# A change to a kernel

A Trainium2 kernel in Tile for eight cores. Each change is traced through the code before it is run; then its result is given, and at the end why.

## The inputs

From the reference program:

~~~python
kernel_name = 'mk_cond_resid_d2_seqx_r2_6880ef'
~~~

The reference program's inputs, by name, type and shape, before any split over the cores:

~~~text
x: bfloat16 [2, 2048, 512]
cond_1024: bfloat16 [2, 512]
L0_cond_W1: bfloat16 [512, 512]
L0_cond_b1: bfloat16 [512]
L0_cond_W2: bfloat16 [512, 512]
L0_cond_b2: bfloat16 [512]
L1_cond_W_z: bfloat16 [512, 512]
L1_cond_U_z: bfloat16 [512, 512]
L1_cond_C_z: bfloat16 [512, 512]
L1_cond_b_z: bfloat16 [512]
L1_cond_W_r: bfloat16 [512, 512]
L1_cond_U_r: bfloat16 [512, 512]
L1_cond_C_r: bfloat16 [512, 512]
L1_cond_b_r: bfloat16 [512]
L1_cond_W: bfloat16 [512, 512]
L1_cond_U: bfloat16 [512, 512]
L1_cond_C: bfloat16 [512, 512]
L1_cond_b: bfloat16 [512]
~~~

## The kernel

This version passes the check below.

~~~python
from concourse import mybir, bass
from concourse.libnrt import PhysicalAddress, get_dma_mask_from_physical, logical_to_physical_core_id
from concourse.masks import make_identity
AF = mybir.ActivationFunctionType
ALU = mybir.AluOpType
F32 = mybir.dt.float32
F16 = mybir.dt.float16
B16 = mybir.dt.bfloat16
GROUPS = [list(range(8))]
NSWEEP = 8
L = 4
def input_shard_spec():
    return {}
def _to_rank0(arm):
    rank = arm.logical % 8
    dst = logical_to_physical_core_id(arm.logical - rank, arm.node_id_4)
    mask = get_dma_mask_from_physical(arm.pa.phys, dst)
    return rank, PhysicalAddress.from_phys(dst, node_id=arm.node_id_4), mask
def kernel(tc, ins, outs):
    nc = tc.nc
    out = outs[0]
    pid = nc.partition_id()
    with tc.sbuf_pool(name="const", bufs=1) as cp, tc.sbuf_pool(name="work", bufs=3) as wp, tc.psum_pool(
        name="ps", bufs=1
    ) as pp:
        def bank(i, shape, dt=F32):
            return pp.tile(shape, dt, name=f"bank{i}", tag=f"b{i}")
        warm = cp.tile([128, 1], F32, name="warm")
        nc.vector.memset(warm[:], 0.0)
        nc.scalar.activation(warm[:], warm[:], AF.Sigmoid)
        ident = cp.tile([128, 128], B16, name="ident")
        make_identity(nc, ident[:])
        w1 = cp.tile([128, 4, 512], B16, name="w1")
        w2 = cp.tile([128, 4, 512], B16, name="w2")
        nc.sync.dma_start(out=w1[:], in_=ins["L0_cond_W1"].rearrange("(o p) i -> p o i", p=128))
        cond = cp.tile([2, 512], B16, name="cond")
        nc.scalar.dma_start(out=cond[:], in_=ins["cond_1024"][:, :])
        bias_names = ["L0_cond_b1", "L0_cond_b2", "L1_cond_b_r", "L1_cond_b", "L1_cond_b_z"]
        braw = cp.tile([20, 128], B16, name="braw")
        for i, n in enumerate(bias_names):
            nc.scalar.dma_start(out=braw[4 * i : 4 * i + 4, :], in_=ins[n].rearrange("(m p) -> m p", p=128))
        nc.sync.dma_start(out=w2[:], in_=ins["L0_cond_W2"].rearrange("(o p) i -> p o i", p=128))
        xs = cp.tile([128, 4, 512], B16, name="xs")
        idx = (pid % 2) * 4 + pid // 2
        xv = ins["x"].rearrange("b (q p j) f -> (b q) p (j f)", q=4, p=128)
        nc.sync.dma_start(out=xs[:].rearrange("p j f -> p (j f)"), in_=xv[bass.ds(idx, 1), :, :].rearrange("a p f -> (a p) f"))
        W, U, CC = {}, {}, {}
        suffix = {"r": "_r", "h": "", "z": "_z"}
        for g in ("z", "h", "r"):
            s = suffix[g]
            W[g] = cp.tile([128, 4, 512], B16, name=f"W{g}")
            CC[g] = cp.tile([128, 4, 512], B16, name=f"C{g}")
            U[g] = cp.tile([128, 4, 512], B16, name=f"U{g}")
            nc.sync.dma_start(out=CC[g][:], in_=ins[f"L1_cond_C{s}"].rearrange("(k p) m -> p k m", p=128))
            nc.sync.dma_start(out=W[g][:], in_=ins[f"L1_cond_W{s}"].rearrange("(k p) m -> p k m", p=128))
        for g in ("r", "z", "h"):
            nc.sync.dma_start(out=U[g][:], in_=ins[f"L1_cond_U{suffix[g]}"].rearrange("(k p) m -> p k m", p=128))
        ps = bank(6, [128, 512], B16)
        for k in range(4):
            nc.tensor.transpose(ps[:, 2 * k : 2 * k + 2], cond[:, k * 128 : (k + 1) * 128], ident[:2, :2])
        nc.tensor.transpose(ps[:, 8:28], braw[:], ident[:20, :20])
        cT = cp.tile([128, 4, 2], B16, name="cT")
        bT = cp.tile([128, 5, 4], F32, name="bT")
        nc.vector.tensor_copy(cT[:].rearrange("p a b -> p (a b)"), ps[:, 0:8])
        nc.vector.tensor_copy(bT[:].rearrange("p a b -> p (a b)"), ps[:, 8:28])
        def transposed(w, nm, bi):
            wt = cp.tile([128, 4, 512], B16, name=nm)
            for i in range(4):
                p_ = bank(bi[i % 2], [128, 512], B16)
                for o in range(4):
                    nc.tensor.transpose(p_[:, o * 128 : (o + 1) * 128], w[:, o, i * 128 : (i + 1) * 128], ident[:])
                if i % 2:
                    nc.vector.tensor_copy(wt[:, i, :], p_[:])
                else:
                    nc.scalar.copy(wt[:, i, :], p_[:])
            return wt
        def small_mm(wt, rhs, p_):
            for m in range(4):
                for k in range(4):
                    nc.tensor.matmul(p_[:, 2 * m : 2 * m + 2], wt[:, k, m * 128 : (m + 1) * 128], rhs[:, k, :], start=(k == 0), stop=(k == 3))
        def biased(p_, row, nm):
            o = cp.tile([128, 4, 2], F32, name=nm)
            nc.vector.tensor_tensor(o[:], p_[:].rearrange("p (m b) -> p m b", b=2), bT[:, row, :].unsqueeze(2).to_broadcast([128, 4, 2]), op=ALU.add)
            return o
        bsel = pid % 2
        with tc.high_priority():
            w1T = transposed(w1, "w1T", (0, 1))
            p_ = bank(7, [128, 8])
            small_mm(w1T, cT, p_)
            hpre = biased(p_, 0, "hpre")
            hsg = cp.tile([128, 4, 2], F32, name="hsg")
            nc.scalar.activation(hsg[:], hpre[:], AF.Sigmoid)
            h1 = cp.tile([128, 4, 2], B16, name="h1")
            nc.vector.tensor_mul(h1[:], hsg[:], hpre[:])
            w2T = transposed(w2, "w2T", (2, 3))
            p_ = bank(7, [128, 8])
            small_mm(w2T, h1, p_)
            gpre = biased(p_, 1, "gpre")
            gate2 = cp.tile([128, 4, 2], F32, name="gate2")
            nc.scalar.activation(gate2[:], gpre[:], AF.Sigmoid)
            nc.vector.tensor_scalar_add(gate2[:], gate2[:], 2.0)
            gme = cp.tile([128, 4], F32, name="gme")
            nc.vector.tensor_copy(gme[:].unsqueeze(2), gate2[:, :, bass.ds(bsel, 1)])
        x1f = cp.tile([128, 4, 4, 128], F32, name="x1f")
        x1b = cp.tile([128, 4, 512], B16, name="x1b")
        xps = []
        for m in range(4):
            p_ = bank((4, 5, 6, 0)[m], [128, 512], B16)
            xps.append(p_)
            for j in range(4):
                nc.tensor.transpose(p_[:, j * 128 : (j + 1) * 128], xs[:, j, m * 128 : (m + 1) * 128], ident[:])
            if m % 2:
                nc.vector.tensor_scalar(x1b[:, m, :], p_[:], gme[:, m : m + 1], None, op0=ALU.mult)
            else:
                nc.scalar.activation(x1b[:, m, :], p_[:], AF.Copy, scale=gme[:, m : m + 1])
        vme, P = {}, {}
        nb = 0
        for g in ("z", "h", "r"):
            p_ = bank(7, [128, 8])
            small_mm(CC[g], cT, p_)
            v2 = biased(p_, {"r": 2, "h": 3, "z": 4}[g], f"v2{g}")
            vme[g] = cp.tile([128, 4], F32, name=f"vme{g}")
            nc.vector.tensor_copy(vme[g][:].unsqueeze(2), v2[:, :, bass.ds(bsel, 1)])
            P[g] = cp.tile([128, 4, 2, 4, 64], B16, name=f"P{g}")
            for m in range(4):
                p_ = bank((1, 2, 3)[nb % 3], [128, 512])
                nb += 1
                for k in range(4):
                    nc.tensor.matmul(p_[:], W[g][:, k, m * 128 : (m + 1) * 128], x1b[:, k, :], start=(k == 0), stop=(k == 3))
                dst = P[g][:, :, :, m, :]
                src = p_[:].rearrange("p (j s c) -> p j s c", j=4, s=2)
                if m % 2:
                    nc.vector.tensor_scalar(dst, src, vme[g][:, m : m + 1], None, op0=ALU.add)
                else:
                    nc.scalar.activation(dst, src, AF.Identity, bias=vme[g][:, m : m + 1])
            if g == "z":
                for m in range(4):
                    nc.vector.tensor_scalar(x1f[:, :, m, :], xps[m][:].rearrange("p (j t) -> p j t", j=4), gme[:, m : m + 1], None, op0=ALU.mult)
        S = [[cp.tile([128, 4, 66], F16, name=f"S{s}{i}") for i in range(2)] for s in range(2)]
        Ax = [cp.tile([128, 4, 66], F16, name=f"Ax{s}") for s in range(2)]
        Bx = [cp.tile([128, 4, 66], F32, name=f"Bx{s}") for s in range(2)]
        for s in range(2):
            nc.gpsimd.memset(Ax[s][:], 0.0)
            nc.gpsimd.memset(Bx[s][:], 0.0)
        carr = [cp.tile([128, 10, 4], F16, name=f"carr{k}") for k in range(NSWEEP - 2)]
        csend = [cp.tile([128, 4], F16, name=f"csend{k}") for k in range(NSWEEP - 2)]
        for t in carr:
            nc.gpsimd.memset(t[:, 0:2, :], 0.0)
        every = cp.tile([128, 8, 4, 512], B16, name="every")
        nc.gpsimd.memset(every[:], 0.0)
        ycast = cp.tile([128, 4, 4, 128], B16, name="ycast")
        yt = cp.tile([128, 4, 512], B16, name="yt")
        NCAR = len(carr)
        def scan(s, nxt):
            if s == 1:
                nc.vector.tensor_copy(Bx[1][:, :, 0:1], S[0][nxt][:, :, 64:65])
            nc.vector.tensor_tensor_scan(
                S[s][nxt][:].rearrange("p m c -> p (m c)"),
                Ax[s][:].rearrange("p m c -> p (m c)"),
                Bx[s][:].rearrange("p m c -> p (m c)"),
                0.0,
                op0=ALU.mult,
                op1=ALU.add,
            )
        with tc.collective(
            replica_groups=GROUPS, shared_outs=[t[:, 2:10, :] for t in carr] + [every[:]], sems=NCAR + 4
        ) as cc:
            def send_carry(sw, nxt):
                if sw < NCAR:
                    nc.gpsimd.tensor_copy(csend[sw][:].unsqueeze(2), S[1][nxt][:, :, 64:65])
                    inc = cc.remote_dma_broadcast_einops(carr[sw][:, 2:10, :], csend[sw][:], remote_sem=cc.sems[sw], repeat="R p f -> S p R f")
                    cc.wait_inc(cc.sems[sw], inc, acquire=[carr[sw][:, 2:10, :]])
            for s in range(2):
                z = cp.tile([128, 4, 256], F16, name=f"iz{s}")
                zc = cp.tile([128, 4, 256], F16, name=f"izc{s}")
                hh = cp.tile([128, 4, 256], F16, name=f"ih{s}")
                zh = cp.tile([128, 4, 256], F16, name=f"izh{s}")
                nc.scalar.activation(z[:], P["z"][:, :, s].rearrange("p j m c -> p j (m c)"), AF.Sigmoid)
                nc.vector.tensor_scalar(zc[:], z[:], -1.0, 1.0, op0=ALU.mult, op1=ALU.add)
                nc.scalar.activation(hh[:], P["h"][:, :, s].rearrange("p j m c -> p j (m c)"), AF.Tanh)
                nc.vector.tensor_mul(zh[:], z[:], hh[:])
                a2 = cp.tile([128, 2, 256], F16, name=f"ia{s}")
                nc.gpsimd.tensor_mul(a2[:, 0], zc[:, 0], zc[:, 1])
                nc.gpsimd.tensor_mul(a2[:, 1], zc[:, 2], zc[:, 3])
                nc.gpsimd.tensor_mul(
                    Ax[s][:, :, 1:65],
                    a2[:, 0].rearrange("p (m c) -> p m c", m=4),
                    a2[:, 1].rearrange("p (m c) -> p m c", m=4),
                )
                prev = zh[:, 0]
                for j in range(1, 4):
                    t1 = wp.tile([128, 256], F16, name=f"it{s}")
                    nc.vector.tensor_mul(t1[:], zc[:, j], prev)
                    if j < 3:
                        t2 = wp.tile([128, 256], F16, name=f"iu{s}")
                        nc.vector.tensor_add(t2[:], t1[:], zh[:, j])
                        prev = t2[:]
                    else:
                        nc.vector.tensor_add(
                            Bx[s][:, :, 1:65],
                            t1[:].rearrange("p (m c) -> p m c", m=4),
                            zh[:, j].rearrange("p (m c) -> p m c", m=4),
                        )
                scan(s, 1)
            send_carry(0, 1)
            def mm(p_, g, rhs, with_p):
                if with_p is not None:
                    nc.tensor.matmul(p_[:].rearrange("p m c -> p (m c)"), ident[:], with_p.rearrange("p m c -> p (m c)"), start=True, stop=False)
                for m in range(4):
                    for k in range(4):
                        nc.tensor.matmul(
                            p_[:, m, :], U[g][:, k, m * 128 : (m + 1) * 128], rhs[:, k, :],
                            start=(with_p is None and k == 0), stop=(k == 3 and (m == 3 or with_p is None)),
                        )
            def wt(nm, dt=F16):
                return wp.tile([128, 4, 64], dt, name=nm)
            def emit_piece(j):
                p_ = bank(6 + j % 2, [128, 512], B16)
                for m in range(4):
                    nc.tensor.transpose(p_[:, m * 128 : (m + 1) * 128], ycast[:, j, m, :], ident[:])
                nc.scalar.copy(yt[:, j, :], p_[:])
            with tc.manual_schedule(engines={mybir.EngineType.PE}):
                for sw in range(1, NSWEEP):
                    last = sw == NSWEEP - 1
                    cur, nxt = sw % 2, (sw + 1) % 2
                    st = [S[s][cur][:, :, 0:64] for s in range(2)]
                    A = [None, None]
                    tl = [{}, {}]
                    for j in range(L):
                        def stage_r(s):
                            pr = bank(3 * s, [128, 4, 64])
                            mm(pr, "r", st[s], P["r"][:, j, s])
                            r = wt(f"r{s}")
                            nc.scalar.activation(r[:], pr[:], AF.Sigmoid)
                            rp = wt(f"rp{s}")
                            nc.vector.tensor_mul(rp[:], r[:], st[s])
                            tl[s]["rp"] = rp
                        def stage_z(s):
                            pz = bank(3 * s + 1, [128, 4, 64])
                            mm(pz, "z", st[s], None)
                            za = wt(f"za{s}", F32)
                            nc.vector.tensor_add(za[:], pz[:], P["z"][:, j, s])
                            zc, z = wt(f"zc{s}"), wt(f"z{s}")
                            nc.scalar.activation(zc[:], za[:], AF.Sigmoid, scale=-1.0)
                            nc.scalar.activation(z[:], za[:], AF.Sigmoid)
                            u = wt(f"u{s}")
                            nc.vector.tensor_mul(u[:], zc[:], st[s])
                            tl[s].update(z=z, zc=zc, u=u)
                            if last:
                                return
                            if j == 0:
                                A[s] = zc[:]
                            elif j < L - 1:
                                An = wt(f"A{s}")
                                nc.gpsimd.tensor_mul(An[:], A[s], zc[:])
                                A[s] = An[:]
                            else:
                                nc.gpsimd.tensor_mul(Ax[s][:, :, 1:65], A[s], zc[:])
                                t_ = wt(f"t{s}")
                                nc.gpsimd.tensor_mul(t_[:], Ax[s][:, :, 1:65], S[s][cur][:, :, 0:64])
                                ut = wt(f"ut{s}")
                                nc.gpsimd.tensor_sub(ut[:], u[:], t_[:])
                                tl[s]["ut"] = ut
                        def stage_h(s):
                            ph = bank(3 * s + 2, [128, 4, 64])
                            mm(ph, "h", tl[s]["rp"], P["h"][:, j, s])
                            hh = wt(f"hh{s}")
                            nc.scalar.activation(hh[:], ph[:], AF.Tanh)
                            zh = wt(f"zh{s}")
                            nc.vector.tensor_mul(zh[:], tl[s]["z"][:], hh[:])
                            if not last and j == L - 1:
                                nc.vector.tensor_add(Bx[s][:, :, 1:65], tl[s]["ut"][:], zh[:])
                                if s == 0:
                                    nc.gpsimd.tensor_copy(
                                        Bx[0][:, :, 0:1].rearrange("p m o -> p (m o)"),
                                        carr[sw - 1][:, bass.ds(pid, 1), :].rearrange("p o m -> p (o m)"),
                                    )
                                scan(s, nxt)
                                if s == 1:
                                    send_carry(sw, nxt)
                                return
                            pn = wt(f"pn{s}")
                            nc.vector.tensor_add(pn[:], tl[s]["u"][:], zh[:])
                            st[s] = pn[:]
                            if last:
                                sl = slice(s * 64, (s + 1) * 64)
                                nc.vector.tensor_add(ycast[:, j, :, sl], x1f[:, j, :, sl], pn[:])
                        stage_r(0)
                        stage_z(0)
                        stage_r(1)
                        if last and j > 0:
                            emit_piece(j - 1)
                        stage_h(0)
                        stage_z(1)
                        stage_h(1)
                emit_piece(3)
            order = [(j, r) for j in range(4) for r in range(8)]
            for arm in tc.SwitchCoreId([mybir.EngineType.Pool], n=128):
                rank, pa, mask = _to_rank0(arm)
                if rank == 0:
                    cc.wait_entry_barrier(synchronizes=[every[:]])
                    for j in range(4):
                        total = 0
                        for src in range(1, 8):
                            phys = logical_to_physical_core_id(arm.logical + src, arm.node_id_4)
                            total += bin(get_dma_mask_from_physical(phys, arm.pa.phys)).count("1")
                        cc.wait_inc(cc.sems[NCAR + j], total, acquire=[every[:, 1:8, j, :]])
                else:
                    for j in range(4):
                        cc.remote_dma(
                            every[:, rank, j, :], yt[:, j, :], remote_sem=cc.sems[NCAR + j],
                            pid=pa.pnc, routing_id=pa.rid, dma_engine_mask=mask,
                        )
        ov = out.rearrange("b (q p j) f -> b q p j f", q=4, p=128)
        for j in range(4):
            nc.sync.dma_start(out=ov[0, 0, :, j, :], in_=yt[:, j, :])
            ev = every[:, :, j, :].rearrange("p (q b) f -> p q b f", b=2)
            nc.sync.dma_start(out=ov[0, 1:4, :, j, :].rearrange("q p f -> p q f"), in_=ev[:, 1:4, 0, :])
            nc.scalar.dma_start(out=ov[1, :, :, j, :].rearrange("q p f -> p q f"), in_=ev[:, :, 1, :])
~~~

## The check

Each version is built for the chip and then run in the instruction-level simulator with its race detector on. The run must end, and the outputs must be finite and agree with the reference within bounds. A version can fail by a data race, a semaphore race, a deadlock, NaN or inf, wrong values, a read of memory that it has not written, or a refusal by the build. The simulator fills memory that was never written with NaN and refuses most reads of bytes that still belong to an earlier tile. Tile gives a tile its slot at its first write; tiles of one tag take their slots in the order in which the code first writes them, while other ready work may be reordered; a deadlock over slots is found when the kernel is built. The race detector takes semaphore waits and drains, with what follows from them, as order. Queue order serves between TensorE's matmuls and transposes, except in the row-tile case below; on another engine it does not order a compute instruction's write after an earlier compute instruction's read, whatever the distance. It also counts as data races, when nothing orders them, two engines on one PSUM bank and 32-partition quadrant, reads included; two matmuls from different row tiles of one tiling mode into one bank and quadrant; and two Pool instructions in which different Q7 cores both read or both write the same 16 partitions, the cores being counted from each operand's start partition. A wait on an engine's compute instruction covers its earlier compute instructions. Most reads of SBUF or PSUM bytes last written under another tensor's name are refused, padding included.

## Change 1, to the kernel above

~~~diff
--- before.py
+++ after.py
@@ -136,7 +136,11 @@
             if g == "z":
                 for m in range(4):
                     nc.vector.tensor_scalar(x1f[:, :, m, :], xps[m][:].rearrange("p (j t) -> p j t", j=4), gme[:, m : m + 1], None, op0=ALU.mult)
-        S = [[cp.tile([128, 4, 66], F16, name=f"S{s}{i}") for i in range(2)] for s in range(2)]
+        S = [[cp.tile([128, 266], F16, name=f"S{s}{i}") for i in range(2)] for s in range(2)]
+        def starts(s, i):
+            return S[s][i][:, 0:264].rearrange("p (m c) -> p m c", m=4)[:, :, 2:66]
+        def ends(s, i):
+            return S[s][i][:, 2:266].rearrange("p (m c) -> p m c", m=4)[:, :, 64:65]
         Ax = [cp.tile([128, 4, 66], F16, name=f"Ax{s}") for s in range(2)]
         Bx = [cp.tile([128, 4, 66], F32, name=f"Bx{s}") for s in range(2)]
         for s in range(2):
@@ -153,9 +157,9 @@
         NCAR = len(carr)
         def scan(s, nxt):
             if s == 1:
-                nc.vector.tensor_copy(Bx[1][:, :, 0:1], S[0][nxt][:, :, 64:65])
+                nc.vector.tensor_copy(Bx[1][:, :, 1:2], ends(0, nxt))
             nc.vector.tensor_tensor_scan(
-                S[s][nxt][:].rearrange("p m c -> p (m c)"),
+                S[s][nxt][:, 1:265],
                 Ax[s][:].rearrange("p m c -> p (m c)"),
                 Bx[s][:].rearrange("p m c -> p (m c)"),
                 0.0,
@@ -167,7 +171,7 @@
         ) as cc:
             def send_carry(sw, nxt):
                 if sw < NCAR:
-                    nc.gpsimd.tensor_copy(csend[sw][:].unsqueeze(2), S[1][nxt][:, :, 64:65])
+                    nc.gpsimd.tensor_copy(csend[sw][:].unsqueeze(2), ends(1, nxt))
                     inc = cc.remote_dma_broadcast_einops(carr[sw][:, 2:10, :], csend[sw][:], remote_sem=cc.sems[sw], repeat="R p f -> S p R f")
                     cc.wait_inc(cc.sems[sw], inc, acquire=[carr[sw][:, 2:10, :]])
             for s in range(2):
@@ -183,7 +187,7 @@
                 nc.gpsimd.tensor_mul(a2[:, 0], zc[:, 0], zc[:, 1])
                 nc.gpsimd.tensor_mul(a2[:, 1], zc[:, 2], zc[:, 3])
                 nc.gpsimd.tensor_mul(
-                    Ax[s][:, :, 1:65],
+                    Ax[s][:, :, 2:66],
                     a2[:, 0].rearrange("p (m c) -> p m c", m=4),
                     a2[:, 1].rearrange("p (m c) -> p m c", m=4),
                 )
@@ -197,7 +201,7 @@
                         prev = t2[:]
                     else:
                         nc.vector.tensor_add(
-                            Bx[s][:, :, 1:65],
+                            Bx[s][:, :, 2:66],
                             t1[:].rearrange("p (m c) -> p m c", m=4),
                             zh[:, j].rearrange("p (m c) -> p m c", m=4),
                         )
@@ -219,82 +223,146 @@
                 for m in range(4):
                     nc.tensor.transpose(p_[:, m * 128 : (m + 1) * 128], ycast[:, j, m, :], ident[:])
                 nc.scalar.copy(yt[:, j, :], p_[:])
-            with tc.manual_schedule(engines={mybir.EngineType.PE}):
-                for sw in range(1, NSWEEP):
-                    last = sw == NSWEEP - 1
-                    cur, nxt = sw % 2, (sw + 1) % 2
-                    st = [S[s][cur][:, :, 0:64] for s in range(2)]
-                    A = [None, None]
-                    tl = [{}, {}]
-                    for j in range(L):
-                        def stage_r(s):
-                            pr = bank(3 * s, [128, 4, 64])
-                            mm(pr, "r", st[s], P["r"][:, j, s])
-                            r = wt(f"r{s}")
-                            nc.scalar.activation(r[:], pr[:], AF.Sigmoid)
-                            rp = wt(f"rp{s}")
-                            nc.vector.tensor_mul(rp[:], r[:], st[s])
-                            tl[s]["rp"] = rp
-                        def stage_z(s):
-                            pz = bank(3 * s + 1, [128, 4, 64])
-                            mm(pz, "z", st[s], None)
-                            za = wt(f"za{s}", F32)
-                            nc.vector.tensor_add(za[:], pz[:], P["z"][:, j, s])
-                            zc, z = wt(f"zc{s}"), wt(f"z{s}")
-                            nc.scalar.activation(zc[:], za[:], AF.Sigmoid, scale=-1.0)
-                            nc.scalar.activation(z[:], za[:], AF.Sigmoid)
-                            u = wt(f"u{s}")
-                            nc.vector.tensor_mul(u[:], zc[:], st[s])
-                            tl[s].update(z=z, zc=zc, u=u)
+            HALF = ((0, 2), (2, 4))
+            T = 3.9
+            offs = ((0.0, 0.69, 1.94), (1.25, 2.63, 3.19))
+            ops = []
+            def at(t, fn, *args):
+                ops.append((t, len(ops), fn, args))
+            st = [starts(s, 1) for s in range(2)]
+            A = [None, None]
+            tl = [{}, {}]
+            def halves(s, g):
+                return [bank(2 * s + h, [128, 2, 64]) for h in range(2)]
+            def mm_half(s, g, rhs, j):
+                ps_ = halves(s, g)
+                for h, (lo, hi) in enumerate(HALF):
+                    nc.tensor.matmul(ps_[h][:].rearrange("p m c -> p (m c)"), ident[:], P[g][:, j, s, lo:hi].rearrange("p m c -> p (m c)"), start=True, stop=False)
+                for k0, k1 in HALF:
+                    for h, (lo, hi) in enumerate(HALF):
+                        for m in range(lo, hi):
+                            for k in range(k0, k1):
+                                nc.tensor.matmul(ps_[h][:, m - lo, :], U[g][:, k, m * 128 : (m + 1) * 128], rhs[:, k, :], start=False, stop=(k == 3 and m == hi - 1))
+                return ps_
+            def pe_r(s, j):
+                tl[s]["pr"] = mm_half(s, "r", st[s], j)
+                tl[s]["r"], tl[s]["rp"] = wt(f"r{s}"), wt(f"rp{s}")
+            def act_r(s, h):
+                lo, hi = HALF[h]
+                nc.scalar.activation(tl[s]["r"][:, lo:hi], tl[s]["pr"][h][:], AF.Sigmoid)
+            def dve_r(s, h):
+                lo, hi = HALF[h]
+                nc.vector.tensor_mul(tl[s]["rp"][:, lo:hi], tl[s]["r"][:, lo:hi], st[s][:, lo:hi])
+            def pe_z(s, j):
+                pz = tl[s]["pz"] = bank(4 + s, [128, 4, 64])
+                mm(pz, "z", st[s], None)
+                tl[s].update(za=wt(f"za{s}", F32), z=wt(f"z{s}"), zc=wt(f"zc{s}"), u=wt(f"u{s}"))
+            def dve_za(s, j):
+                nc.vector.tensor_add(tl[s]["za"][:], tl[s]["pz"][:], P["z"][:, j, s])
+            def act_z(s):
+                nc.scalar.activation(tl[s]["z"][:], tl[s]["za"][:], AF.Sigmoid)
+            def act_zc(s):
+                nc.scalar.activation(tl[s]["zc"][:], tl[s]["za"][:], AF.Sigmoid, scale=-1.0)
+            def dve_u(s):
+                nc.vector.tensor_mul(tl[s]["u"][:], tl[s]["zc"][:], st[s])
+            def pool_a(s, j):
+                zc = tl[s]["zc"]
+                if j == 0:
+                    A[s] = zc[:]
+                else:
+                    An = wt(f"A{s}")
+                    nc.gpsimd.tensor_mul(An[:], A[s], zc[:])
+                    A[s] = An[:]
+            def pool_ap(s, cur):
+                tl[s]["ap"] = wt(f"ap{s}")
+                nc.gpsimd.tensor_mul(tl[s]["ap"][:], A[s], starts(s, cur))
+            def pool_w(s):
+                tl[s]["w"] = wt(f"w{s}")
+                nc.gpsimd.tensor_sub(tl[s]["w"][:], st[s], tl[s]["ap"][:])
+            def dve_ut(s):
+                nc.vector.tensor_mul(tl[s]["u"][:], tl[s]["zc"][:], tl[s]["w"][:])
+            def dve_ax(s):
+                nc.vector.tensor_mul(Ax[s][:, :, 2:66], A[s], tl[s]["zc"][:])
+            def pe_h(s, j):
+                tl[s]["ph"] = mm_half(s, "h", tl[s]["rp"], j)
+                tl[s].update(hh=wt(f"hh{s}"), zh=wt(f"zh{s}"), pn=wt(f"pn{s}"))
+            def act_h(s, h):
+                lo, hi = HALF[h]
+                nc.scalar.activation(tl[s]["hh"][:, lo:hi], tl[s]["ph"][h][:], AF.Tanh)
+            def dve_zh(s, h):
+                lo, hi = HALF[h]
+                nc.vector.tensor_mul(tl[s]["zh"][:, lo:hi], tl[s]["z"][:, lo:hi], tl[s]["hh"][:, lo:hi])
+            def dve_pn(s, h):
+                lo, hi = HALF[h]
+                nc.vector.tensor_add(tl[s]["pn"][:, lo:hi], tl[s]["u"][:, lo:hi], tl[s]["zh"][:, lo:hi])
+                if h == 1:
+                    st[s] = tl[s]["pn"][:]
+            def dve_y(s, j):
+                sl = slice(s * 64, (s + 1) * 64)
+                nc.vector.tensor_add(ycast[:, j, :, sl], x1f[:, j, :, sl], st[s])
+            def pool_carry(sw):
+                nc.gpsimd.tensor_copy(
+                    Bx[0][:, :, 1:2].rearrange("p m o -> p (m o)"),
+                    carr[sw - 1][:, bass.ds(pid, 1), :].rearrange("p o m -> p (o m)"),
+                )
+            def dve_b(s, h):
+                lo, hi = HALF[h]
+                nc.vector.tensor_add(Bx[s][:, lo:hi, 2:66], tl[s]["u"][:, lo:hi], tl[s]["zh"][:, lo:hi])
+            def dve_scan(s, h, nxt):
+                lo, hi = HALF[h]
+                if s == 1:
+                    nc.vector.tensor_copy(Bx[1][:, lo:hi, 1:2], ends(0, nxt)[:, lo:hi])
+                f = lambda t: t[:, lo:hi].rearrange("p m c -> p (m c)")
+                nc.vector.tensor_tensor_scan(S[s][nxt][:, 1 + lo * 66 : 1 + hi * 66], f(Ax[s]), f(Bx[s]), 0.0, op0=ALU.mult, op1=ALU.add)
+                if h == 1:
+                    st[s] = starts(s, nxt)
+            for sw in range(1, NSWEEP):
+                last = sw == NSWEEP - 1
+                cur, nxt = sw % 2, (sw + 1) % 2
+                for j in range(L):
+                    base = ((sw - 1) * L + j) * T
+                    for s in range(2):
+                        tr, tz, th = (base + o for o in offs[s])
+                        at(tr, pe_r, s, j)
+                        at(tz, pe_z, s, j)
+                        at(th, pe_h, s, j)
+                        for h in range(2):
+                            at(tr + 0.74 + 0.16 * h, act_r, s, h)
+                            at(tr + 1.04 + 0.16 * h, dve_r, s, h)
+                            at(th + 0.74 + 0.16 * h, act_h, s, h)
+                            at(th + 1.04 + 0.16 * h, dve_zh, s, h)
+                        at(tz + 0.75, dve_za, s, j)
+                        at(tz + 1.22, act_z, s)
+                        at(tz + 1.53, act_zc, s)
+                        if last or j < L - 1:
+                            at(tz + 1.80, dve_u, s)
+                        else:
+                            at(tr + 0.01, pool_w, s)
+                            at(tz + 1.80, dve_ut, s)
+                            at(tz + 1.81, dve_ax, s)
+                        if not last and j < L - 1:
+                            at(tz + 1.81, pool_a, s, j)
+                            if j == L - 2:
+                                at(tz + 1.82, pool_ap, s, cur)
+                        if last or j < L - 1:
+                            for h in range(2):
+                                at(th + 1.31 + 0.16 * h, dve_pn, s, h)
                             if last:
-                                return
-                            if j == 0:
-                                A[s] = zc[:]
-                            elif j < L - 1:
-                                An = wt(f"A{s}")
-                                nc.gpsimd.tensor_mul(An[:], A[s], zc[:])
-                                A[s] = An[:]
-                            else:
-                                nc.gpsimd.tensor_mul(Ax[s][:, :, 1:65], A[s], zc[:])
-                                t_ = wt(f"t{s}")
-                                nc.gpsimd.tensor_mul(t_[:], Ax[s][:, :, 1:65], S[s][cur][:, :, 0:64])
-                                ut = wt(f"ut{s}")
-                                nc.gpsimd.tensor_sub(ut[:], u[:], t_[:])
-                                tl[s]["ut"] = ut
-                        def stage_h(s):
-                            ph = bank(3 * s + 2, [128, 4, 64])
-                            mm(ph, "h", tl[s]["rp"], P["h"][:, j, s])
-                            hh = wt(f"hh{s}")
-                            nc.scalar.activation(hh[:], ph[:], AF.Tanh)
-                            zh = wt(f"zh{s}")
-                            nc.vector.tensor_mul(zh[:], tl[s]["z"][:], hh[:])
-                            if not last and j == L - 1:
-                                nc.vector.tensor_add(Bx[s][:, :, 1:65], tl[s]["ut"][:], zh[:])
-                                if s == 0:
-                                    nc.gpsimd.tensor_copy(
-                                        Bx[0][:, :, 0:1].rearrange("p m o -> p (m o)"),
-                                        carr[sw - 1][:, bass.ds(pid, 1), :].rearrange("p o m -> p (o m)"),
-                                    )
-                                scan(s, nxt)
-                                if s == 1:
-                                    send_carry(sw, nxt)
-                                return
-                            pn = wt(f"pn{s}")
-                            nc.vector.tensor_add(pn[:], tl[s]["u"][:], zh[:])
-                            st[s] = pn[:]
-                            if last:
-                                sl = slice(s * 64, (s + 1) * 64)
-                                nc.vector.tensor_add(ycast[:, j, :, sl], x1f[:, j, :, sl], pn[:])
-                        stage_r(0)
-                        stage_z(0)
-                        stage_r(1)
-                        if last and j > 0:
-                            emit_piece(j - 1)
-                        stage_h(0)
-                        stage_z(1)
-                        stage_h(1)
-                emit_piece(3)
-            order = [(j, r) for j in range(4) for r in range(8)]
+                                at(th + 1.7, dve_y, s, j)
+                        else:
+                            if s == 0:
+                                at(th, pool_carry, sw)
+                            for h in range(2):
+                                at(th + 1.31 + 0.2 * h, dve_b, s, h)
+                                at(th + 1.52 + 0.2 * h, dve_scan, s, h, nxt)
+                            if s == 1:
+                                at(th + 1.9, send_carry, sw, nxt)
+                    if last:
+                        at(base + T + 1.24, emit_piece, j)
+            E_ = mybir.EngineType
+            with tc.manual_schedule(engines={E_.PE, E_.Activation, E_.DVE}):
+                for _, _, fn, args in sorted(ops, key=lambda o: o[:2]):
+                    fn(*args)
             for arm in tc.SwitchCoreId([mybir.EngineType.Pool], n=128):
                 rank, pa, mask = _to_rank0(arm)
                 if rank == 0:
@@ -312,8 +380,9 @@
                             pid=pa.pnc, routing_id=pa.rid, dma_engine_mask=mask,
                         )
         ov = out.rearrange("b (q p j) f -> b q p j f", q=4, p=128)
-        for j in range(4):
-            nc.sync.dma_start(out=ov[0, 0, :, j, :], in_=yt[:, j, :])
-            ev = every[:, :, j, :].rearrange("p (q b) f -> p q b f", b=2)
-            nc.sync.dma_start(out=ov[0, 1:4, :, j, :].rearrange("q p f -> p q f"), in_=ev[:, 1:4, 0, :])
-            nc.scalar.dma_start(out=ov[1, :, :, j, :].rearrange("q p f -> p q f"), in_=ev[:, :, 1, :])
+        with tc.manual_schedule(engines={mybir.EngineType.SP}):
+            for j in range(4):
+                nc.sync.dma_start(out=ov[0, 0, :, j, :], in_=yt[:, j, :])
+                ev = every[:, :, j, :].rearrange("p (q b) f -> p q b f", b=2)
+                nc.sync.dma_start(out=ov[0, 1:4, :, j, :].rearrange("q p f -> p q f"), in_=ev[:, 1:4, 0, :])
+                nc.sync.dma_start(out=ov[1, :, :, j, :].rearrange("q p f -> p q f"), in_=ev[:, :, 1, :])
~~~

### Trace

**Step 1. The diff in order.**
- `S[s][i]` changes from `[128, 4, 66]` to `[128, 266]` F16, with the views `starts` and `ends`.
- `scan` writes `S[s][nxt][:, 1:265]`. The carry column of `Bx` moves from 0 to 1.
- `send_carry` reads `ends(1, nxt)`.
- The first sweep's `Ax` and `Bx` payloads move to columns 2:66.
- The sweep loop becomes a list `ops`, sorted by time and emitted with PE, Activation and DVE in manual order. The r and h stages are split over banks 2s and 2s+1, z uses bank 4+s, and the output transposes keep 6 and 7. Tags `t`, `ut` go and `ap`, `w` come; the `Ax` product moves from Pool to DVE.
- The final stores all go on `nc.sync`, in manual order.

**Step 2. Do the shifted views line up?** Scan element e = 66m + c lands at S flat 1 + 66m + c.
- c=0 has A=0 and B=0, so it writes 0 at 66m+1.
- c=1 has A=0 and B=carry, so the carry lands at 66m+2.
- c=2..65 land at 66m+3..66m+66.

`starts` covers 66m+2..66m+65: the carry, then the results of the first 63 chunks. `ends` takes 2+66m+64 = 66m+66, the last result. For m=3 that is 264, inside 1:265. Flats 0 and 265 are never written, yet `starts` begins at 2 and `ends` selects only 66, 132, 198, 264. No unwritten byte is read.

**Step 3. Are `Ax` and `Bx` columns 0 and 1 defined?** `nc.gpsimd.memset(Ax[s][:], 0.0)` and the same for `Bx` cover all 66 columns. Payload writes touch only 2:66, and carries only 1:2. Column 1 of `Ax` is therefore always zero, which resets the recurrence at each m.

**Step 4. Split scans.** For h=0, `S[...][:, 1:133]` takes 132 elements of `Ax[:, 0:2]`. For h=1, 133:265 takes the other 132. The second half starts from 0.0, and its first A is 0, so nothing needs to cross. `ends(0, nxt)[:, 0:2]` is flats 66 and 132, both written by half 0. An F16 start at element 1 is 2-byte aligned, which the Trainium skill's SBUF page accepts as element alignment. All operands start at partition 0, so the quadrant hazard does not arise.

**Step 5. Sorted times for s=0, first trip (base 0).**
- `pe_r` 0; `pe_z` 0.69; `act_r` 0.74, 0.90; `dve_r` 1.04, 1.20.
- `dve_za` 1.44; `act_z` 1.91; `pe_h` 1.94; `act_zc` 2.22; `dve_u` 2.49; `pool_a` 2.50.
- `act_h` 2.68, 2.84; `dve_zh` 2.98, 3.14; `dve_pn` 3.25, 3.41. Next `pe_r` 3.90.

Every producer precedes its consumer, and `st[0]` is replaced at 3.41, before 3.90.

**Step 6. s=1, where times cross the next base.**
- `pe_r` 1.25; `act_r` 1.99, 2.15; `dve_r` 2.29, 2.45; `pe_z` 2.63; `pe_h` 3.19; `dve_za` 3.38.
- `act_z` 3.85; `act_h` 3.93, 4.09; `act_zc` 4.16; `dve_zh` 4.23, 4.39; `dve_u` 4.43; `pool_a` 4.44.
- `dve_pn` 4.50, 4.66. Next `pe_r` 5.15, next `pe_z` 6.53.

No `tl[1]` entry is replaced while an older op still needs it.

**Step 7. Middle trip, j=2 to j=3.** `pool_ap` for s=1 is at base2+4.45, which is base3+0.55. `pool_w` is at base3+1.26, after `st[1]` changed at base3+0.76. Then `dve_ut` 4.43, `dve_ax` 4.44, `dve_b` 4.50 and 4.70, `dve_scan` 4.71 and 4.91, `send_carry` 5.09, next `pe_r` 5.15. For s=0 the scans are at 3.46 and 3.66, so `ends(0, nxt)` is ready for s=1, and `pool_carry` at 1.94 precedes the scan. `sw`, `cur` and `nxt` are passed as arguments, so late binding does not bite.

**Step 8. Is the algebra kept?** Before: ut = zc·st − (A·zc)·S0. Now: w = st − A·S0, and ut = zc·w. These are equal, with different F16 rounding. `A[s]` at `pool_ap` is the product for j=0..2, since `pool_a` precedes it by 0.01. `dve_ax` multiplies the same product by the last zc. The rounding stays at F16 scale; no large deviation appears.

**Step 9. PSUM groups.** `mm_half` opens banks 2s and 2s+1 with an identity matmul, `start=True`, over 128 columns each; all later matmuls have `start=False`. The PSUM page says a first matmul clears its own bank only, so the two interleaved groups do not clear each other. Every column's bit is set before the additions. Each half holds 128 FP32 columns, 512 bytes, within a bank. `act_r` on half 0 while PE finishes half 1 touches a different bank. In bank 4+s each m restarts with k=0 after the previous m has closed, so the cleared bits hurt no unfinished group.

**Step 10. Could one-slot banks deadlock?** Banks 0 and 1 go from `pr` to `ph` at 1.94, after both `act_r` (0.90), and back at 3.90 after `act_h` (2.84). Banks 2 and 3 change at 3.19 after 2.15, and at 5.15 after 4.09. Banks 4 and 5 are read by `dve_za` before the next `pe_z`. Since emission order is itself a legal serial order, the three fixed queues hold no cycle.

**Step 11. Work slots, three per tag.** A zc of j=0 lives until `pool_a` of j=1; the `A` tag has two writes per sweep; pn lives one trip. At j=3 of a non-last sweep, `pn` is named but not written, so it takes no slot. Space: four tags of 512 bytes × 3 leave and four arrive; `S` grows by 4 bytes per tile.

**Step 12. Carries.** Sends run for 0..5 and reads use `carr[sw - 1]` for sw 1..6, so `carr[5]` is sent at sw=5 and read at sw=6. Each has its own semaphore and `csend`. The Pool copy into `csend` needs the local scan, which needs nothing from that same wait, so no cross-core circle forms.

**Step 13. Last sweep and stores.** `dve_y` for s=1 is at base+4.89; `emit_piece(j)` at base+5.14, on bank 6 or 7. Every `ycast` half is written first. The SP stores read `yt` and `every` only; the Pool waits acquire `every[:, 1:8, j, :]`, and the stores read ranks 1..7. Moving the third store from Activation to SP adds no dependency that points backward.

**Step 14. Weighing.** No fault was found. The riskiest new access is the shifted `starts`/`ends` pair over the split scan output; it closes on `S[s][nxt][:, 1 + lo * 66 : 1 + hi * 66]`, which writes every element the views read. Residual risk lies in a mis-timed closure or a scheduler limit that the printed lines do not show. The forecast is a pass.

Verdict before the run: it passes the check (chance of passing: 83 in 100).

### Result

The version passed the check.

## Why change 1 passed

A near version read memory that it had not written, or went out of bounds:

~~~text
concourse.bass_interp.WorkerFailure: Worker process crashed during simulation: 1 (exit code 1), 2 (exit code 1), 3 (exit code 1), 4 (exit code 1), 5 (exit code 1), 6 (exit code 1), 7 (exit code 1), 8 (exit code 1)
Worker 1 raised RuntimeError: Attempt to read data for sbuf tensor u1_635 (id: 100) accessed memory that's uninitialized
(The other workers' errors are in this exception's `raised`, and on stderr.)
~~~

From that version to this one:

~~~diff
--- before.py
+++ after.py
@@ -336,13 +336,13 @@
                         at(tz + 1.53, act_zc, s)
                         if last or j < L - 1:
-                            at(tz + 1.97, dve_u, s)
+                            at(tz + 1.80, dve_u, s)
                         else:
                             at(tr + 0.01, pool_w, s)
-                            at(tz + 1.97, dve_ut, s)
-                            at(tz + 1.98, dve_ax, s)
+                            at(tz + 1.80, dve_ut, s)
+                            at(tz + 1.81, dve_ax, s)
                         if not last and j < L - 1:
-                            at(tz + 1.98, pool_a, s, j)
+                            at(tz + 1.81, pool_a, s, j)
                             if j == L - 2:
-                                at(tz + 1.99, pool_ap, s, cur)
+                                at(tz + 1.82, pool_ap, s, cur)
                         if last or j < L - 1:
                             for h in range(2):
~~~

The code sets the rule. `sorted(ops, key=lambda o: o[:2])` fixes emission order, and a reader of a fresh tile that is emitted before the tile's writer reads bytes that this writer has not written.

The tightest pair that spans the z and h offsets is `dve_u` and `dve_pn` of s=1; `pool_a` and `pool_ap` are only 0.01 apart, but both are counted from tz, so the offsets cannot reverse them. There `offs` puts z late: tz = 2.63, th = 3.19. `pe_z` gives `u` a fresh tile through `u=wt(f"u{s}")`. `at(tz + 1.80, dve_u, s)` places its write at 4.43. `at(th + 1.31 + 0.16 * h, dve_pn, s, h)` places the first half's read at 4.50, so the margin is 0.07.

The near version used `tz + 1.97`, which is 4.60: after half 0 of `dve_pn` (4.50), before half 1 (4.66). Half 0 would then read the new `u` tile unwritten. That agrees with "sbuf tensor u1_635 ... uninitialized"; the message does not name the reading instruction, but only `dve_pn` and `dve_b` read `u`, and both start at `th + 1.31`. For s=0 even 1.97 gives 2.66, ahead of 3.25, which fits a message naming `u1`.

At j = L - 1 the same margin protects `dve_b`: `dve_ut` at 4.43 before 4.50. The near offset would put it at 4.60 there too.

The trace in hindsight. Step 6 decided it: it lists `dve_u` 4.43 and `dve_pn` 4.50, 4.66, and both recount correctly. Step 7 does the same for `dve_ut` 4.43 before `dve_b` 4.50. Yet step 6 closes only on no `tl[1]` entry being replaced early, and the last step names the shifted `starts`/`ends` views as the riskiest access. The 0.07 gap between write and read of `u`, where the near version broke, was never singled out. The pass settles, for the simulator, the last step's doubt about a mis-timed closure or scheduler limit; it settles nothing about the chip.

To carry over. Where emission order comes from sorted time offsets, compute each producer's and consumer's key for every stream separately, and look for the smallest gap: streams with different stage offsets can reverse a pair that is safe in the other.
